# Softmax pieces packed two to a position, aggregation lag cut from 12 to 10, and ScalarE's edge-phase work reordered

A Trainium2 kernel in raw Bass, reviewed for correctness before it was run.

## The reference

~~~python
import numpy as np
import jax
import jax.numpy as jnp
def _softmax(x, axis=-1):
    return jax.nn.softmax(x, axis=axis)
def _gelu(x):
    return jax.nn.gelu(x, approximate=True)
def _silu(x):
    return jax.nn.silu(x)
def _sigmoid(x):
    return jax.nn.sigmoid(x)
def _layernorm(x, axis=-1, eps=1e-05):
    m = jnp.mean(x, axis=axis, keepdims=True)
    v = jnp.var(x, axis=axis, keepdims=True)
    return (x - m) / jnp.sqrt(v + eps)
def _scatter_add(tgt, idx, src, axis=0):
    return tgt.at[idx].add(src)
def _segment_sum(src, seg, n):
    return jax.ops.segment_sum(src, seg, n)
kernel_name = 'mk_gnn_resnorm_d1_gnn_r8_9a40d8'
def setup_inputs(seed: int=0):
    np.random.seed(seed)
    _w = jnp.asarray
    def _rec_inputs():
        import jax
        import jax.numpy as jnp
        _gk = jax.random.key(seed)
        x = -0.0004942 + 1 * jax.random.normal(jax.random.fold_in(_gk, 1), (6250, 128), jnp.float32)
        src = jax.random.randint(jax.random.fold_in(_gk, 2), (100000,), 0, 6250, jnp.int32)
        dst = jax.random.randint(jax.random.fold_in(_gk, 3), (100000,), 0, 6250, jnp.int32)
        _o = jnp.argsort(dst, stable=True)
        src = src[_o]
        dst = dst[_o]
        edge_type_6 = jax.random.randint(jax.random.fold_in(_gk, 12), (100000,), 0, 6, jnp.int32)
        node_type_3 = jax.random.randint(jax.random.fold_in(_gk, 13), (6250,), 0, 3, jnp.int32)
        return (x, src, dst, edge_type_6, node_type_3)
    x, src, dst, edge_type_6, node_type_3 = _rec_inputs()
    def _L0_gnn_setup():
        import jax, jax.numpy as jnp
        import numpy as np
        N, E, D_IN, H, HD = (3750, 30000, 128, 4, 32)
        NT, ET, L = (3, 6, 5)
        D = H * HD
        def typed_linear(x, types, W):
            out = jnp.zeros((x.shape[0], W.shape[-1]), x.dtype)
            for t in range(W.shape[0]):
                out = out + jnp.where((types == t)[:, None], x @ W[t], jnp.float32(0.0))
            return out
        def typed_linear_heads(xe, types, W):
            out = jnp.zeros(xe.shape, xe.dtype)
            for t in range(W.shape[1]):
                yt = jnp.einsum('ehd,hdo->eho', xe, W[:, t])
                out = out + jnp.where((types == t)[:, None, None], yt, jnp.float32(0.0))
            return out
        def hgt_conv(x, src, dst, ntype, etype, Wk, Wq, Wv, Wa, pri, att, msg, skip):
            n = x.shape[0]
            k = typed_linear(x, ntype, Wk).reshape(n, H, HD)
            q = typed_linear(x, ntype, Wq).reshape(n, H, HD)
            v = typed_linear(x, ntype, Wv).reshape(n, H, HD)
            kw = typed_linear_heads(k[src], etype, att)
            a = jnp.sum(kw * q[dst], axis=-1) * pri[:, etype].T / np.float32(np.sqrt(HD))
            amax = jax.ops.segment_max(a, dst, num_segments=n)
            amax = jnp.where(jnp.isfinite(amax), amax, jnp.float32(0.0))
            ae = jnp.exp(a - amax[dst])
            w = ae / jax.ops.segment_sum(ae, dst, num_segments=n)[dst]
            m = typed_linear_heads(v[src], etype, msg) * w[:, :, None]
            h = jax.ops.segment_sum(m, dst, num_segments=n).reshape(n, D)
            h = typed_linear(h, ntype, Wa)
            alpha = jax.nn.sigmoid(skip)[ntype][:, None]
            return h * alpha + x * (jnp.float32(1.0) - alpha)
        key = jax.random.key(seed)
        ks = jax.random.split(key, 12)
        s_in = np.float32(1.0 / np.sqrt(D_IN))
        s_d = np.float32(1.0 / np.sqrt(D))
        s_hd = np.float32(1.0 / np.sqrt(HD))
        return dict(x=jax.random.normal(ks[0], (N, D_IN), jnp.float32), Wk=jax.random.normal(ks[1], (L, NT, D_IN, D), jnp.float32) * s_in, Wq=jax.random.normal(ks[2], (L, NT, D_IN, D), jnp.float32) * s_in, Wv=jax.random.normal(ks[3], (L, NT, D_IN, D), jnp.float32) * s_in, Wa=jax.random.normal(ks[4], (L, NT, D, D), jnp.float32) * s_d, rel_pri=jnp.ones((L, H, ET), jnp.float32), rel_att=jax.random.normal(ks[5], (L, H, ET, HD, HD), jnp.float32) * s_hd, rel_msg=jax.random.normal(ks[6], (L, H, ET, HD, HD), jnp.float32) * s_hd, skip=jnp.ones((L, NT), jnp.float32), src=jax.random.randint(ks[7], (E,), 0, N, jnp.int32), dst=jax.random.randint(ks[8], (E,), 0, N, jnp.int32), ntype=jax.random.randint(ks[9], (N,), 0, NT, jnp.int32), etype=jax.random.randint(ks[10], (E,), 0, ET, jnp.int32))
    _L0_gnn_all = _L0_gnn_setup()
    _L0_gnn_in = {k: v for k, v in _L0_gnn_all.items() if k in ('Wk', 'Wq', 'Wv', 'Wa', 'rel_pri', 'rel_att', 'rel_msg', 'skip')}
    del _L0_gnn_all
    return {'x': x, 'src': src, 'dst': dst, 'edge_type_6': edge_type_6, 'node_type_3': node_type_3, 'L0_gnn_Wk': _L0_gnn_in['Wk'], 'L0_gnn_Wq': _L0_gnn_in['Wq'], 'L0_gnn_Wv': _L0_gnn_in['Wv'], 'L0_gnn_Wa': _L0_gnn_in['Wa'], 'L0_gnn_rel_pri': _L0_gnn_in['rel_pri'], 'L0_gnn_rel_att': _L0_gnn_in['rel_att'], 'L0_gnn_rel_msg': _L0_gnn_in['rel_msg'], 'L0_gnn_skip': _L0_gnn_in['skip']}
def reference(x, src, dst, edge_type_6, node_type_3, L0_gnn_Wk, L0_gnn_Wq, L0_gnn_Wv, L0_gnn_Wa, L0_gnn_rel_pri, L0_gnn_rel_att, L0_gnn_rel_msg, L0_gnn_skip):
    import jax
    import jax.numpy as jnp
    def _L0_gnn_ref(x, Wk, Wq, Wv, Wa, rel_pri, rel_att, rel_msg, skip, src, dst, ntype, etype):
        import jax, jax.numpy as jnp
        import numpy as np
        N, E, D_IN, H, HD = (3750, 30000, 128, 4, 32)
        NT, ET, L = (3, 6, 5)
        D = H * HD
        def typed_linear(x, types, W):
            out = jnp.zeros((x.shape[0], W.shape[-1]), x.dtype)
            for t in range(W.shape[0]):
                out = out + jnp.where((types == t)[:, None], x @ W[t], jnp.float32(0.0))
            return out
        def typed_linear_heads(xe, types, W):
            out = jnp.zeros(xe.shape, xe.dtype)
            for t in range(W.shape[1]):
                yt = jnp.einsum('ehd,hdo->eho', xe, W[:, t])
                out = out + jnp.where((types == t)[:, None, None], yt, jnp.float32(0.0))
            return out
        def hgt_conv(x, src, dst, ntype, etype, Wk, Wq, Wv, Wa, pri, att, msg, skip):
            n = x.shape[0]
            k = typed_linear(x, ntype, Wk).reshape(n, H, HD)
            q = typed_linear(x, ntype, Wq).reshape(n, H, HD)
            v = typed_linear(x, ntype, Wv).reshape(n, H, HD)
            kw = typed_linear_heads(k[src], etype, att)
            a = jnp.sum(kw * q[dst], axis=-1) * pri[:, etype].T / np.float32(np.sqrt(HD))
            amax = jax.ops.segment_max(a, dst, num_segments=n)
            amax = jnp.where(jnp.isfinite(amax), amax, jnp.float32(0.0))
            ae = jnp.exp(a - amax[dst])
            w = ae / jax.ops.segment_sum(ae, dst, num_segments=n)[dst]
            m = typed_linear_heads(v[src], etype, msg) * w[:, :, None]
            h = jax.ops.segment_sum(m, dst, num_segments=n).reshape(n, D)
            h = typed_linear(h, ntype, Wa)
            alpha = jax.nn.sigmoid(skip)[ntype][:, None]
            return h * alpha + x * (jnp.float32(1.0) - alpha)
        h = x
        for l in range(L):
            h = hgt_conv(h, src, dst, ntype, etype, Wk[l], Wq[l], Wv[l], Wa[l], rel_pri[l], rel_att[l], rel_msg[l], skip[l])
        return h
    x = _layernorm(x + _L0_gnn_ref(x, L0_gnn_Wk, L0_gnn_Wq, L0_gnn_Wv, L0_gnn_Wa, L0_gnn_rel_pri, L0_gnn_rel_att, L0_gnn_rel_msg, L0_gnn_skip, src, dst, node_type_3, edge_type_6), axis=-1)
    return x
_drawn_inputs = setup_inputs
def setup_inputs(seed=0):
    import zlib
    import numpy as np
    out = dict(_drawn_inputs(seed))
    spreads = {'L0_gnn_rel_pri': (1.0, 0.6), 'L0_gnn_skip': (1.0, 0.6)}
    factors = {'L0_gnn_Wk': 8.0,
     'L0_gnn_Wq': 8.0,
     'L0_gnn_Wv': 8.0,
     'L0_gnn_Wa': 8.0,
     'L0_gnn_rel_att': 8.0,
     'L0_gnn_rel_msg': 8.0}
    for name, (base, spread) in spreads.items():
        noise = np.random.default_rng([zlib.crc32(name.encode()), seed]).standard_normal(out[name].shape)
        drawn = base * np.exp(spread * noise) if base else spread * noise
        out[name] = jnp.asarray(drawn.astype(out[name].dtype))
    for name, factor in factors.items():
        out[name] = (out[name] * factor).astype(out[name].dtype)
    return out
~~~

## The kernel before

This version passed the check below.

Parts that the change does not touch are left out, as marked.

~~~python
from contextlib import ExitStack
import concourse.bass as bass
from concourse import mybir
F32 = mybir.dt.float32
BF16 = mybir.dt.bfloat16
I32 = mybir.dt.int32
ALU = mybir.AluOpType
ACT = mybir.ActivationFunctionType
AX = mybir.AxisListType.X
P = 128
N, E, D, H, HD = 6250, 100000, 128, 4, 32
NT, ET, L = 3, 6, 5
TILES = -(-N // P)
LAST = N - (TILES - 1) * P
CHUNKS = -(-E // P)
CB = -(-CHUNKS // P)
STEPS = CHUNKS + TILES - 1
QUADS = -(-STEPS // 4)
SP_ = 4 * QUADS
BS, BQ = 32, 8
BLOCKS = QUADS // BQ
assert BLOCKS * BQ == QUADS and BS * H == P and BS == 4 * BQ
RING = 2 * BQ
LAG = BQ + 4
ITERS = (QUADS - 2 * RING) // RING
assert QUADS == 2 * RING + ITERS * RING
TU = 8
TN = 13
TNS = -(-TILES // TN)
assert TN >= 8
TITERS = (TILES - 1 - 2 * TU) // TU
assert TILES == 2 * TU + TITERS * TU + 1
ROW = 2 * D
AW = D + H
BIG = 1.5e38
NO_DST = 30000.0
EPS = 1e-5
R4 = D // 32
def gnn(nc, x, src, dst, etype, ntype, Wk, Wq, Wv, Wa, pri, att, msg, skip, out):
    table = nc.dram_tensor("table", (TILES * P * ET, ROW), F32, kind="Internal").ap()
    table_tiles = table.rearrange("(t p e) c -> t p (e c)", p=P, e=ET)
    with ExitStack() as ctx:
        def sb(name, shape, dt=F32):
            return ctx.enter_context(nc.sbuf_tensor(name, shape, dt))
        def sem(name):
            return ctx.enter_context(nc.semaphore(name))
        ps = ctx.enter_context(nc.psum_tensor("ps", [P, 8, 512], F32))
        psf = ps[:].rearrange("p b c -> p (b c)")
        ident = sb("ident", [P, P])
        identb = sb("identb", [P, P], BF16)
        iota_n = sb("iota_n", [P, P])
        iota_nb = sb("iota_nb", [P, P], BF16)
        iota_p = sb("iota_p", [P, 1])
        ones = sb("ones", [P, P])
        pick = sb("pick", [P, 2, 4])
        idx = sb("idx", [P, SP_], I32)
        dloc = sb("dloc", [P, SP_])
        tile_of = sb("tile_of", [1, SP_], I32)
        idx_now = sb("idx_now", [P, 2, BS], I32)
        seg_cap = sb("seg_cap", [P, BLOCKS, P + 1], BF16)
        lane_cap = sb("lane_cap", [P, BLOCKS, P], BF16)
        join = sb("join", [H, SP_ + 1], BF16)
        join_fwd = sb("join_fwd", [H, BLOCKS, BS + 1], BF16)
        join_bwd = sb("join_bwd", [H, SP_], BF16)
        same_step = sb("same_step", [P, BS])
        same_head = sb("same_head", [P, H])
        same_headT = sb("same_headT", [H, P])
        cap4 = sb("cap4", [H, H])
        meets = sb("meets", [P, 2, BLOCKS])
        tmask = sb("tmask", [P, TILES, NT])
        alpha = sb("alpha", [P, L, TILES])
        beta = sb("beta", [P, L, TILES])
        zeros = sb("zeros", [P, AW], BF16)
        wk = sb("wk", [P, NT, D])
        wq = sb("wq", [P, NT, D])
        wv = sb("wv", [P, NT, D])
        wa = sb("wa", [P, NT, D])
        attw = sb("attw", [P, ET, D])
        msgw = sb("msgw", [P, ET, D])
        priw = sb("priw", [P, H, ET])
        h = sb("h", [P, TILES, D])
        qn = sb("qn", [P, TILES, D])
        acc_ = sb("acc", [P, TILES + 1, AW])
        acc = acc_[:, 0:TILES, :]
        rows = sb("rows", [P, RING, 4, ROW])
        oh = sb("oh", [P, 2, 4, P], BF16)
        ohT = sb("ohT", [P, 2, 4, P])
        ohf = sb("ohf", [P, 2, 4, P])
        prod = sb("prod", [P, 2, 4 * D])
        wmsg = sb("wmsg", [P, 2, 4, AW])
# ... lines 91 to 106 left out
        def carve(*shape):
# ... lines 108 to 112 left out
            assert off[0] <= RING * 4 * ROW
            return v
        tab = carve(2, ET * ROW).rearrange("p (b e c) -> p b e c", b=2, e=ET)
        hm = carve(2, NT * D).rearrange("p (b t c) -> p b t c", b=2, t=NT)
# ... lines 117 to 128 left out
        s_hm = sem("masked_ready")
        s_tr = sem("transposed")
        s_hmT = sem("masked_transposed")
        s_kvq = sem("kvq_done")
        s_kvT = sem("kv_copied")
        s_qn = sem("q_copied")
        s_tabp = sem("table_products")
        s_tabk = sem("table_k_half")
        s_tabv = sem("table_v_half")
        s_tabst = [sem(f"table_stored{i}") for i in range(2)]
        s_hn = sem("normalised")
        s_g = sem("wa_product")
        s_h = sem("h_updated")
        s_gath = [sem(f"gathered{i}") for i in range(RING)]
        s_oh = [sem(f"onehot_ready{i}") for i in range(2)]
        s_ohp = sem("onehot_transposed")
        s_ohT = sem("onehot_copied")
        s_qe = sem("q_expanded")
        s_dot = sem("dots_done")
        s_wm = sem("weighted_ready")
        s_ohf = sem("onehot32_ready")
        s_agg = sem("summed")
        s_add = sem("accumulated")
        s_smp = sem("softmax_products")
        s_smd = sem("softmax_dve")
        s_sme = sem("exp_done")
        s_act = sem("gates_and_roots")
        s_out = sem("out_stored")
        def positions(eng, body):
            for k in range(RING):
                body(k, k, 0, k // BQ)
            with eng.Fori(0, ITERS) as it:
                for k in range(RING):
                    body(it * RING + (RING + k), k, it + 1, it * 2 + (2 + k // BQ))
            for q in range(QUADS - RING, QUADS + LAG + 1):
                body(q, q % RING, q // RING, q // BQ)
        def tiles(eng, body):
            for k in range(TU):
                body(k, k % 2, k // 2)
            with eng.Fori(0, TITERS) as it:
                for k in range(TU):
                    body(it * TU + (TU + k), k % 2, it * (TU // 2) + (TU + k) // 2)
            for k in range(TILES - TU - 1, TILES):
                body(k, k % 2, k // 2)
        def stores_before(l, b, pair):
            return (l * (TILES - TILES // 2 if b == 0 else TILES // 2) + pair) * 16
        def at(i, n=1):
            return bass.ds(i, n)
        def tiles_of(q, engine):
            _, ts = nc.values_load_multi_w_load_instructions(
                tile_of[0:1, at(4 * q, 4)], engines=[engine], min_val=0, max_val=TILES - 1,
                skip_runtime_bounds_check_because="a step's tile counts the tiles 1..TILES-1 that began before it")
            return ts
        def is_first(v, n=1):
            return isinstance(v, int) and v < n
        def beyond(v, total=QUADS):
            return isinstance(v, int) and v >= total
        def summed(q):
            a = q - LAG
            return None if is_first(a, 0) or beyond(a) else a
        def piece(slot, n):
            k = slot % BQ
            return (None, None) if k > 3 or is_first(n) or beyond(n - 1, BLOCKS) else (k, n - 1)
        def is_last(v, total):
            return isinstance(v, int) and v == total - 1
        def hold(eng, semaphore, value):
            eng.wait_ge(semaphore, value)
            eng.sem_inc(s_held, 1)
        def end_phase(eng, number):
            eng.drain().then_inc(s_phase, 1)
            hold(eng, s_phase, 5 * number)
        PER = 3
        def number(l, k):
            return 2 + l * PER + k
        def layers(eng, edges_, output_, project_, last=None):
            end_phase(eng, 1)
            project_(0, 0)
            end_phase(eng, 2)
            def one(l):
                edges_(l)
                end_phase(eng, number(l, 1))
                output_(l)
                end_phase(eng, number(l, 2))
            with eng.Fori(0, L - 1) as l:
                one(l)
                project_(l + 1, 1)
                end_phase(eng, number(l, 3))
            one(L - 1)
            if last:
                last()
        def tr_base(l, out_):
            return l * (2 * TILES) + (TILES if out_ else 0)
        SM = 4
        raw_dst = flat[:, 8192:8192 + CB * P]
        dst_f = flat[:, 8192 + CB * P:8192 + 2 * CB * P]
        step_dst = flat[:, 8192 + 2 * CB * P:8192 + 2 * CB * P + SP_]
        raw_src = flat[:, 11264:11264 + CB * P]
        idx_f = flat[:, 11264 + CB * P:11264 + 2 * CB * P]
        iota_s = flat[:, 13312:13312 + SP_]
        step_chunk = flat[:, 13312 + SP_:13312 + 2 * SP_]
        def prep_arrays():
            return ((dst_f.rearrange("p (k c) -> p k c", k=CB), 0),
                    (idx_f.rearrange("p (k c) -> p k c", k=CB), 1))
        def prep_sel(kb):
            return flat[:, 1024 + kb * SP_:1024 + (kb + 1) * SP_]
        def prep_dst():
            return step_dst
        block = ctx.enter_context(nc.Block())
        @block.sync
        def _(sp):
            full = (E // P) // P
            rest = E // P - full * P
            tail = E - (E // P) * P
            for a, b in ((dst, 0), (src, 1), (etype, 2)):
                v = (raw_dst, raw_src, flat[:, 0:CB * P])[b]
                v = v.bitcast(I32).rearrange("p (k c) -> p k c", k=CB)
                sp.wait_ge(s_pool0, 3)
                sp.dma_start(v[:, 0:full, :], a[0:full * P * P].rearrange("(k p c) -> p k c", p=P, c=P)
                             ).then_inc(s_load, 16)
                sp.dma_start(v[0:rest, full, :],
                             a[full * P * P:(full * P + rest) * P].rearrange("(p c) -> p c", c=P)
                             ).then_inc(s_load, 16)
                sp.dma_start(v[rest:rest + 1, full, 0:tail],
# ... lines 252 to 275 left out
            WN = 16 * (3 * R4 + 2 * H + 1)
# ... lines 277 to 286 left out
            def project_(l, later):
# ... lines 288 to 293 left out
                for b in range(2):
                    n = TILES - TILES // 2 if b == 0 else TILES // 2
                    hold(sp, s_tabst[b], l * (n * 16) + n * 16)
            sp.wait_ge(s_pool0, 3)
# ... lines 298 to 311 left out
        def _(pool):
# ... lines 313 to 338 left out
            def edges_(l):
                def body(q, slot, use, n):
                    if beyond(q):
                        return
                    if not is_first(q, RING):
                        hold(pool, s_wm, l * QUADS + q - (RING - 1))
                    half = slot // BQ
                    if slot % BQ == 0:
                        pool.tensor_copy(idx_now[:, half, :], idx[:, at(4 * q, BS)])
                        pool.drain()
                    for j in range(4):
                        c = 4 * (slot % BQ) + j
                        pool.indirect_dma_start(
                            out=rows[:, slot, j, :], out_offset=None, in_=table,
                            in_offset=bass.IndirectOffsetOnAxis(ap=idx_now[:, half, c:c + 1], axis=0)
                        ).then_inc(s_gath[slot], 16)
                positions(pool, body)
            def output_(l):
# ... lines 357 to 375 left out
        def _(pe):
# ... lines 377 to 401 left out
            for a, v in enumerate((acc_, qn)):
                pe.wait_ge(s_pre, 5 + a)
                v = v[:].rearrange("p t c -> p (t c)")
                for n in range(BLOCKS):
                    pe.transpose(psf[:, n * P:(n + 1) * P], v[:, n * P:(n + 1) * P], ident[:])
                if a == 0:
                    pe.matmul(ps[:, 7, 0:BLOCKS], prod[:, 1, P:2 * P], dloc[:, 0:BLOCKS * BS:BS], start=True, stop=True)
                pe.drain().then_inc(s_prepe, 1)
            def turn(l, out_):
                def go(t, b):
                    pe.wait_ge(s_hm, tr_base(l, out_) + t + 1)
# ... lines 413 to 416 left out
                    last.then_inc(s_tr, 1)
                return go
            def project_(l, later):
                go = turn(l, 0)
                def products(t, b):
                    if not is_first(t):
# ... lines 423 to 455 left out
            def output_(l):
                go = turn(l, 1)
                def body(t, b, pair):
                    if is_first(t):
# ... lines 460 to 470 left out
            def edges_(l):
                def turn_onehot(q, b, pair):
                    pe.wait_ge(s_oh[b], l * (QUADS // 2) + pair + 1)
                    if not is_first(q):
                        pe.wait_ge(s_ohT, l * QUADS + q)
                    pb = ps[:, 0, :].bitcast(BF16)
                    for j in range(4):
                        last = pe.transpose(pb[:, j * P:(j + 1) * P], oh[:, b, j, :], identb[:])
                    last.then_inc(s_ohp, 1)
                def softmax_piece(k, n, par):
                    g = l * (SM * BLOCKS) + SM * n
                    if k == 0:
                        if not is_first(n):
                            hold(pe, s_smd, g)
                        hold(pe, s_dot, l * QUADS + BQ * n + BQ)
                        pe.transpose(ps[:, 1, 0:P], score[:, par, :], ident[:]).then_inc(s_smp, 1)
                    if k == 1:
                        hold(pe, s_smd, g + 1)
                        pe.matmul(ps[0:H, 1, 0:2 * BS], same_head[:], ends[:].rearrange("p e s -> p (e s)"),
                                  start=True, stop=True).then_inc(s_smp, 1)
                    if k == 2:
                        hold(pe, s_smd, g + 2)
                        pe.matmul(ps[:, 1, 2 * BS:4 * BS], same_headT[:], carry[:].rearrange("p e s -> p (e s)"),
                                  start=True, stop=True).then_inc(s_smp, 1)
                    if k == 3:
                        hold(pe, s_sme, l * BLOCKS + n + 1)
                        pe.transpose(ps[:, 1, P:2 * P], aT[:], ident[:])
                        pe.matmul(ps[:, 1, 2 * P:2 * P + H], ones[0:H, :], fade4[:, 1, :],
                                  start=True, stop=True).then_inc(s_smp, 1)
                def body(q, slot, use, n):
                    b = slot % 2
                    if is_first(q):
                        turn_onehot(0, 0, 0)
                    if not beyond(q + 1):
                        turn_onehot(q + 1, 1 - b, use * (RING // 2) + (slot + 1) // 2)
                    if not beyond(q):
                        ts = tiles_of(q, mybir.EngineType.PE)
                        pe.wait_ge(s_ohT, l * QUADS + q + 1)
                        if not is_first(q, 2):
                            pe.wait_ge(s_dot, l * QUADS + q - 1)
                        for j in range(4):
                            last = pe.matmul(ps[:, 2 + b, j * P:(j + 1) * P], ohT[:, b, j, :],
                                             qn[:, at(ts[j]), :].rearrange("p a c -> p (a c)"),
                                             start=True, stop=True)
                        last.then_inc(s_qe, 1)
                    a = summed(q)
                    if a is not None:
                        ta = tiles_of(a, mybir.EngineType.PE)
                        pe.wait_ge(s_ohf, l * QUADS + a + 1)
                        pe.wait_ge(s_wm, l * QUADS + a + 1)
                        if not is_first(a, 2):
                            pe.wait_ge(s_add, l * QUADS + a - 1)
                        for i in range(2):
                            bank = ps[:, 4 + 2 * b + i, :]
                            pe.matmul(bank[:, AW:2 * AW], identb[:], zeros[:], start=True, stop=True)
                            pe.matmul(bank[:, 0:AW], ohf[:, b, 2 * i, :], wmsg[:, b, 2 * i, :],
                                      start=False, stop=True, skip_group_check=True)
                            on = nc.s_assert_within(
                                ta[2 * i + 1] - ta[2 * i], 0, 1,
                                skip_runtime_bounds_check_because="a step moves on by one tile at most")
                            last = pe.matmul(bank[:, at(on * AW, AW)],
                                             ohf[:, b, 2 * i + 1, :], wmsg[:, b, 2 * i + 1, :],
                                             start=False, stop=True, skip_group_check=True)
                        last.then_inc(s_agg, 1)
                    k, m = piece(slot, n)
                    if k is not None:
                        softmax_piece(k, m, 1 - slot // BQ)
                positions(pe, body)
            layers(pe, edges_, output_, project_)
        @block.scalar
        def _(act):
            def copied(l, out_):
                def body(t, b, pair):
                    act.wait_ge(s_tr, tr_base(l, out_) + t + 1)
                    if not is_first(t, 2):
                        act.wait_ge(s_g if out_ else s_kvq, l * TILES + t - 1)
                    act.copy(hmT[:, b].rearrange("p a c -> p (a c)"), ps[:, b, 0:NT * P]).then_inc(s_hmT, 1)
                return body
            def project_(l, later):
                turned = copied(l, 0)
                def v_half(t, b, pair):
                    act.wait_ge(s_tabp, l * TILES + t + 1)
                    if not is_first(t, 2):
                        act.wait_ge(s_tabst[b], stores_before(l, b, pair))
                    act.copy(tab[:, b, :, D:ROW].rearrange("p (k e) c -> p k e c", k=2),
                             ps[:, 6:8, 0:3 * D].rearrange("p k (e c) -> p k e c", e=3)).then_inc(s_tabv, 1)
                def body(t, b, pair):
                    if is_first(t):
                        turned(0, 0, 0)
                    if not is_last(t, TILES):
                        turned(t + 1, 1 - b, None)
                    act.wait_ge(s_kvq, l * TILES + t + 1)
                    if not is_first(t, 2):
                        act.wait_ge(s_tabp, l * TILES + t - 1)
                    act.copy(kvT[:, b].rearrange("p a c -> p (a c)"), ps[:, 2 + b, 0:2 * P]).then_inc(s_kvT, 1)
                    if not is_first(t):
                        v_half(t - 1, 1 - b, pair - 1 + b)
                    if is_last(t, TILES):
                        v_half(t, b, pair)
                tiles(act, body)
            def edges_(l):
                squares = prod[:, 1, :].bitcast(BF16).rearrange("p (u c) -> p u c", u=2)
                def onehot(out_, q, b, turn, used=None):
                    if isinstance(q, int):
                        act.drain()
                    for j in range(4):
                        act.activation(squares[:, turn % 2, j * P:(j + 1) * P], iota_n[:], ACT.Square,
                                       bias=dloc[:, at(4 * q + j)], scale=-1.0)
                    act.drain()
                    if used is not None:
                        act.wait_ge(s_agg, used)
                    return act.activation(out_[:, b].rearrange("p s c -> p (s c)"), squares[:, turn % 2, :],
                                          ACT.Relu, bias=ones[:, 0:1], scale=-1.0)
                def body(q, slot, use, n):
                    b = slot % 2
                    turn = 3 * (slot // 2)
                    if is_first(q):
                        onehot(oh, 0, 0, 1).then_inc(s_oh[0], 1)
                    if not beyond(q):
                        act.wait_ge(s_ohp, l * QUADS + q + 1)
                        if not is_first(q, 2):
                            act.wait_ge(s_qe, l * QUADS + q - 1)
                        act.copy(ohT[:, b].rearrange("p s c -> p (s c)"),
                                 ps[:, 0, :].bitcast(BF16)[:, 0:4 * P]).then_inc(s_ohT, 1)
                    k, m = piece(slot, n)
                    if k == 3:
                        act.wait_ge(s_smd, l * (SM * BLOCKS) + SM * m + 3)
                        act.activation(fade4[:, 1, :], fade4[:, 0, :], ACT.Exp)
                        act.activation(aT[:], aT[:], ACT.Exp).then_inc(s_sme, 1)
                    if b == 0 and not beyond(q + 2):
                        onehot(oh, q + 2, b, turn).then_inc(s_oh[b], 1)
                    a = summed(q + 1)
                    if a is not None:
                        onehot(ohf, a, 1 - b, turn + 1 + b, None if is_first(a, 2) else l * QUADS + a - 1).then_inc(s_ohf, 1)
                positions(act, body)
            act.wait_ge(s_load, 16 * 12)
            act.activation(beta[:, :, 0:NT], alpha[:, :, 0:NT], ACT.Exp, scale=-1.0).then_inc(s_act, 1)
            def last():
                act.wait_ge(s_smd, L * SM * BLOCKS + 1)
                act.activation(prod[:, 0, 0:TILES], prod[:, 1, 0:TILES], ACT.Sqrt).then_inc(s_act, 1)
            layers(act, edges_, lambda l: tiles(act, copied(l, 1)), project_, last)
        @block.vector
        def _(dve):
            f2 = "p a b c -> p (a b c)"
            half = SP_ // 2
            dve.wait_ge(s_pool0, 4)
            dve.tensor_scalar(ident[:], iota_n[:], iota_p[:], None, ALU.is_equal)
            dve.tensor_scalar(identb[:], iota_n[:], iota_p[:], None, ALU.is_equal)
            for e, lane in enumerate((0, P - 1)):
                dve.tensor_scalar(pick[:, e, :], iota_p[:].broadcast_to((P, 4)), float(lane), None, ALU.is_equal)
            dve.wait_ge(s_load, 16 * 12)
            (dstf, _), (idxf, _) = prep_arrays()
            dve.tensor_copy(dstf, raw_dst.bitcast(I32).rearrange("p (k c) -> p k c", k=CB))
            dve.scalar_tensor_tensor(
                out=idxf, in0=raw_src.bitcast(I32).rearrange("p (k c) -> p k c", k=CB),
                scalar=float(ET), in1=flat[:, 0:CB * P].bitcast(I32).rearrange("p (k c) -> p k c", k=CB),
                op0=ALU.mult, op1=ALU.add)
            dve.drain()
            scratch = wmsg[:].rearrange(f2)[:, 0:CB * P]
            for t in range(1, TILES):
                dve.tensor_scalar(scratch.rearrange("p (k c) -> p k c", k=CB), dstf, float(P * t), None,
                                  ALU.is_lt, ALU.add, accum_out=prod[:, 0, t:t + 1])
                if t < TILES - 1:
                    dve.drain()
            dve.drain().then_inc(s_pre, 1)
            T1 = TILES - 1
            whole = prod[0:T1, 1, 0:1].bitcast(I32)
            rank = prod[0:T1, 1, 1:2]
            dve.wait_ge(s_prepe, 1)
            dve.tensor_copy(whole, ps[0:T1, 0, 0:1])
            dve.drain()
            dve.tensor_scalar(whole, whole, 7, None, ALU.arith_shift_right)
            dve.drain()
            dve.tensor_scalar(rank, whole, float(CHUNKS - 1), None, ALU.min)
            dve.drain()
            dve.tensor_tensor(rank, rank, iota_p[0:T1, :], ALU.add)
            dve.drain()
            dve.tensor_scalar(wmsg[:].rearrange(f2)[0:T1, 0:SP_], iota_s[0:T1, :], rank, None, ALU.is_gt)
            dve.drain().then_inc(s_pre, 1)
            def two(v):
                return v.rearrange("p (k c) -> p k c", k=2)
            dve.wait_ge(s_prepe, 2)
            dve.tensor_copy(two(tile_of[:]), ps[0:1, 0:2, 0:half])
            dve.tensor_tensor(two(step_chunk), two(iota_s), ps[:, 0:2, 0:half], ALU.subtract)
            dve.drain()
            for kb in range(CB):
                dve.tensor_scalar(prep_sel(kb), step_chunk, float(-P * kb), iota_p[:], ALU.add, ALU.is_equal)
            dve.drain().then_inc(s_pre, 1)
            dve.wait_ge(s_prepe, 3)
            dve.tensor_copy(two(prep_dst()), ps[:, 2:4, 0:half])
            dve.tensor_copy(two(idx[:]), ps[:, 4:6, 0:half])
            dve.drain()
            dve.scalar_tensor_tensor(out=two(dloc[:]), in0=ps[:, 0:2, 0:half], scalar=float(-P),
                                     in1=two(prep_dst()), op0=ALU.mult, op1=ALU.add)
            def repeated(v):
                return v[:, 0:4 * QUADS].rearrange("p (s h) -> p s h", h=1).broadcast_to((P, 4 * QUADS, H))
            dstr, dlocr = (v[:].rearrange("p t c -> p (t c)")[:, 0:BLOCKS * P].rearrange("p (s h) -> p s h", h=H)
                           for v in (acc_, qn))
            dve.tensor_scalar(prod[:, 1, P:2 * P], ones[:], ident[:, 0:1], None, ALU.mult)
# ... lines 670 to 673 left out
            def to_cap(o, v):
                return dve.tensor_scalar(o, v, 2 * BIG, -BIG, ALU.mult, ALU.add)
            dve.wait_ge(s_prepe, 4)
            first = flat[0:H, 0:SP_]
# ... lines 678 to 691 left out
            def by_block(v):
                return v[:, 0:4 * QUADS].rearrange("p (n s) -> p n s", s=BS)
            dve.tensor_tensor(join_fwd[:, :, 1:BS + 1], by_block(one), by_block(join), ALU.min)
            dve.tensor_tensor(join_bwd[:], one, join[:, 1:SP_ + 1], ALU.min)
            NB = BLOCKS * P
# ... lines 697 to 700 left out
            dve.tensor_copy(key, in_psum)
            dve.tensor_scalar(meets[:, 0, :], ps[:, 7, 0:BLOCKS], iota_p[:], None, ALU.is_equal)
            dve.drain().then_inc(s_pre, 1)
            dve.tensor_scalar(meets[:, 1, :], meets[:, 0, :], -1.0, 1.0, ALU.mult, ALU.add)
# ... lines 705 to 785 left out
            def edges_(l):
                def onehot(q, b):
                    for j in range(4):
                        last = dve.tensor_scalar(oh[:, b, j, :], iota_nb[:], dloc[:, at(4 * q + j)], None,
                                                 ALU.is_equal)
                    return last
                def softmax_piece(k, n, par):
                    g = l * (SM * BLOCKS) + SM * n
                    def maxima():
                        dve.tensor_tensor_scan(mT[:], seg_now[:, 0:P], mT[:], -BIG, ALU.min, ALU.max)
# ... lines 796 to 842 left out
                            out=fade[:], in0=ps[:, 1, 2 * P:2 * P + H],
                            scalar=meets[:, 0, at(n)], in1=meets[:, 1, at(n)].broadcast_to((P, H)),
                            op0=ALU.mult, op1=ALU.add)
                    dve.drain().then_inc(s_smd, 1)
                def body(q, slot, use, n):
                    b = slot % 2
                    a = summed(q)
                    if is_first(q):
                        onehot(1, 1).then_inc(s_oh[1], 1)
                        dve.memset(acc_[:], 0.0)
                        dve.drain()
                    if a is not None:
                        aslot = (slot + RING - LAG) % RING
                        w = weight[:, aslot // BQ, (aslot % BQ) * 4 * H:(aslot % BQ + 1) * 4 * H].rearrange(
                            "p (s h) -> p s h", h=H)
                        if not is_first(a, 2):
                            dve.wait_ge(s_agg, l * QUADS + a - 1)
                        dve.tensor_tensor(
                            wmsg[:, b, :, 0:D].rearrange("p s (h c) -> p s h c", h=H),
                            rows[:, aslot, :, D:ROW].rearrange("p s (h c) -> p s h c", h=H),
                            w.rearrange("p s (h c) -> p s h c", c=1).broadcast_to((P, 4, H, HD)), ALU.mult)
                        dve.tensor_copy(wmsg[:, b, :, D:AW], w).then_inc(s_wm, 1)
                    if b == 1 and not beyond(q + 2):
                        dve.wait_ge(s_ohp, l * QUADS + q + 1)
                        onehot(q + 2, b).then_inc(s_oh[b], 1)
                    c = summed(q - 1)
                    if c is not None:
                        ts = tiles_of(c, mybir.EngineType.DVE)
                    def add_window(i):
                        if c is not None:
                            window = acc_[:, at(ts[2 * i], 2), :].rearrange("p a c -> p (a c)")
                            dve.tensor_tensor(window, window, ps[:, 4 + 2 * (1 - b) + i, 0:2 * AW], ALU.add)
                    if not beyond(q):
                        dve.wait_ge(s_qe, l * QUADS + q + 1)
                        dve.wait_ge(s_gath[slot], (l * (QUADS // RING) + use) * 64 + 64)
                        dve.tensor_tensor(prod[:, 0, :].rearrange("p (s c) -> p s c", s=4),
                                          ps[:, 2 + b, :].rearrange("p (s c) -> p s c", s=4),
                                          rows[:, slot, :, 0:D], ALU.mult)
                    if c is not None:
                        dve.wait_ge(s_agg, l * QUADS + c + 1)
                    add_window(0)
                    dve.drain()
                    if not beyond(q):
                        dve.tensor_reduce(score[:, slot // BQ, (slot % BQ) * 4 * H:(slot % BQ + 1) * 4 * H
                                                ].rearrange("p (s h) -> p s h", h=H),
                                          prod[:, 0, :].rearrange("p (s h c) -> p s h c", s=4, h=H),
                                          AX, ALU.add).then_inc(s_dot, 1)
                    add_window(1)
                    if c is None:
                        dve.drain()
                    else:
                        dve.drain().then_inc(s_add, 1)
                    if a is not None and aslot % BQ == 0 and not is_first(a):
                        t0 = tiles_of(a, mybir.EngineType.DVE)[0]
                        msgs = acc[:, at(t0), 0:D].rearrange("p a (h c) -> p (a h) c", h=H)
                        exps = acc[:, at(t0), D:AW].rearrange("p a h -> p (a h)")
                        dve.tensor_tensor(msgs, msgs, fade[:].rearrange("p (h c) -> p h c", c=1
                                                                       ).broadcast_to((P, H, HD)), ALU.mult)
                        dve.tensor_tensor(exps, exps, fade[:], ALU.mult)
                        dve.drain()
                    k, m = piece(slot, n)
                    if k is not None:
                        softmax_piece(k, m, 1 - slot // BQ)
                positions(dve, body)
            def last():
                xin = flat[:, 0:TILES * D].rearrange("p (t c) -> p t c", t=TILES)
                stat = prod[:, 1, 0:TILES]
                bc = stat.rearrange("p (t c) -> p t c", c=1).broadcast_to((P, TILES, D))
                dve.wait_ge(s_x, 64)
                dve.tensor_tensor(h[:, 0:TILES - 1, :], h[:, 0:TILES - 1, :], xin[:, 0:TILES - 1, :], ALU.add)
                dve.tensor_tensor(h[0:LAST, TILES - 1, :], h[0:LAST, TILES - 1, :], xin[0:LAST, TILES - 1, :], ALU.add)
                dve.drain()
                dve.tensor_reduce(stat, h[:], AX, ALU.add)
                dve.drain()
                dve.tensor_scalar(stat, stat, 1.0 / D, None, ALU.mult)
                dve.drain()
                dve.tensor_tensor(h[:], h[:], bc, ALU.subtract)
                dve.drain()
                dve.tensor_tensor(acc[:, :, 0:D], h[:], h[:], ALU.mult)
                dve.drain()
                dve.tensor_reduce(stat, acc[:, :, 0:D], AX, ALU.add)
                dve.drain()
                dve.tensor_scalar(stat, stat, 1.0 / D, EPS, ALU.mult, ALU.add)
                dve.drain().then_inc(s_smd, 1)
                dve.wait_ge(s_act, 2)
                dve.reciprocal(stat, prod[:, 0, 0:TILES])
                dve.drain()
                dve.tensor_tensor(h[:], h[:], bc, ALU.mult)
                dve.drain().then_inc(s_h, 1)
            layers(dve, edges_, output_, project_, last)
_INS = ['x', 'src', 'dst', 'edge_type_6', 'node_type_3', 'L0_gnn_Wk', 'L0_gnn_Wq', 'L0_gnn_Wv', 'L0_gnn_Wa',
        'L0_gnn_rel_pri', 'L0_gnn_rel_att', 'L0_gnn_rel_msg', 'L0_gnn_skip']
def kernel(**inputs):
    import numpy as _np
    import concourse.bacc as _bacc
    from concourse import mybir as _mybir
    from concourse.bass_utils import run_bass_kernel_spmd as _run
    nc = _bacc.Bacc("TRN2", target_bir_lowering=False, num_devices=1)
    arrays, args = {}, []
    for name in _INS:
        a = _np.ascontiguousarray(inputs[name])
        arrays[f"in_{name}"] = a
        args.append(nc.dram_tensor(f"in_{name}", a.shape, _mybir.dt.from_np(a.dtype), kind="ExternalInput").ap())
    args.append(nc.dram_tensor("out_0", (N, D), _mybir.dt.float32, kind="ExternalOutput").ap())
    gnn(nc, *args)
    r = _run(nc, [arrays], core_ids=[0])
    return r.results[0]["out_0"]
~~~

## The change

The change shortens the software pipeline of the edge phase. Each block's four softmax pieces now run two per position, at the first two positions of the next block, so weights are ready two positions sooner and `LAG` falls from `BQ + 4` to `BQ + 2`. On ScalarE the fp32 one-hot for the aggregation is built before the exponentials and the bf16 one-hot. The one-hot that TensorE's summing needs then need not wait behind the longer softmax round trip. Fewer drain positions remain at the end of each layer, and gathers get more slack in the row ring.

~~~diff
--- before.py
+++ after.py
@@ -20,9 +20,9 @@
 BS, BQ = 32, 8
 BLOCKS = QUADS // BQ
 assert BLOCKS * BQ == QUADS and BS * H == P and BS == 4 * BQ
 RING = 2 * BQ
-LAG = BQ + 4
+LAG = BQ + 2
 ITERS = (QUADS - 2 * RING) // RING
 assert QUADS == 2 * RING + ITERS * RING
 TU = 8
 TN = 13
@@ -185,11 +185,11 @@
             return isinstance(v, int) and v >= total
         def summed(q):
             a = q - LAG
             return None if is_first(a, 0) or beyond(a) else a
-        def piece(slot, n):
+        def pieces(slot, n):
             k = slot % BQ
-            return (None, None) if k > 3 or is_first(n) or beyond(n - 1, BLOCKS) else (k, n - 1)
+            return () if k > 1 or is_first(n) or beyond(n - 1, BLOCKS) else ((2 * k, n - 1), (2 * k + 1, n - 1))
         def is_last(v, total):
             return isinstance(v, int) and v == total - 1
         def hold(eng, semaphore, value):
             eng.wait_ge(semaphore, value)
@@ -531,10 +531,9 @@
                             last = pe.matmul(bank[:, at(on * AW, AW)],
                                              ohf[:, b, 2 * i + 1, :], wmsg[:, b, 2 * i + 1, :],
                                              start=False, stop=True, skip_group_check=True)
                         last.then_inc(s_agg, 1)
-                    k, m = piece(slot, n)
-                    if k is not None:
+                    for k, m in pieces(slot, n):
                         softmax_piece(k, m, 1 - slot // BQ)
                 positions(pe, body)
             layers(pe, edges_, output_, project_)
         @block.scalar
@@ -591,18 +590,17 @@
                         if not is_first(q, 2):
                             act.wait_ge(s_qe, l * QUADS + q - 1)
                         act.copy(ohT[:, b].rearrange("p s c -> p (s c)"),
                                  ps[:, 0, :].bitcast(BF16)[:, 0:4 * P]).then_inc(s_ohT, 1)
-                    k, m = piece(slot, n)
-                    if k == 3:
+                    a = summed(q + 1)
+                    if a is not None:
+                        onehot(ohf, a, 1 - b, turn + 1 + b, None if is_first(a, 2) else l * QUADS + a - 1).then_inc(s_ohf, 1)
+                    for m in [m for k, m in pieces(slot, n) if k == 3]:
                         act.wait_ge(s_smd, l * (SM * BLOCKS) + SM * m + 3)
                         act.activation(fade4[:, 1, :], fade4[:, 0, :], ACT.Exp)
                         act.activation(aT[:], aT[:], ACT.Exp).then_inc(s_sme, 1)
                     if b == 0 and not beyond(q + 2):
                         onehot(oh, q + 2, b, turn).then_inc(s_oh[b], 1)
-                    a = summed(q + 1)
-                    if a is not None:
-                        onehot(ohf, a, 1 - b, turn + 1 + b, None if is_first(a, 2) else l * QUADS + a - 1).then_inc(s_ohf, 1)
                 positions(act, body)
             act.wait_ge(s_load, 16 * 12)
             act.activation(beta[:, :, 0:NT], alpha[:, :, 0:NT], ACT.Exp, scale=-1.0).then_inc(s_act, 1)
             def last():
@@ -899,10 +897,9 @@
                         dve.tensor_tensor(msgs, msgs, fade[:].rearrange("p (h c) -> p h c", c=1
                                                                        ).broadcast_to((P, H, HD)), ALU.mult)
                         dve.tensor_tensor(exps, exps, fade[:], ALU.mult)
                         dve.drain()
-                    k, m = piece(slot, n)
-                    if k is not None:
+                    for k, m in pieces(slot, n):
                         softmax_piece(k, m, 1 - slot // BQ)
                 positions(dve, body)
             def last():
                 xin = flat[:, 0:TILES * D].rearrange("p (t c) -> p t c", t=TILES)
~~~

## The check

The check is the build for the chip, then a run in the instruction-level simulator with its race detector on. The run must end, and the outputs must be finite and agree with the reference within bounds. The ways it can end:

A. it passes
B. a data race: two accesses to the same memory (SBUF, PSUM or DRAM) that nothing orders, a PSUM bank conflict among them
C. a semaphore race: a wait that different increments can meet, or an increment or clear that is not ordered with a wait and can change what the wait sees
D. deadlock or hang: instructions wait on each other for ever, whether the build finds the cycle, the simulator stops, or the run times out
E. NaN or inf turns up in an output or on the way
F. wrong values: finite, but they differ from the reference by more than the check allows
G. a read of memory that was never written or still holds another tile's data, or an access out of bounds
H. the build refuses the kernel: no space, an operand or instruction that the hardware rules do not allow, or a check of the builder such as low-precision accumulation
I. the chip stops the program with an error

## The review, before the run

Constants: `QUADS` = 208, `BLOCKS` = 26, `RING` = 16, `ITERS` = 11, `LAG` = 10.

**Trip counts, safe.** `positions` now ends at q = 218. `summed(217)` = 207 is the last aggregation and `summed(q - 1)` at q = 218 is the last add. Block 25's pieces run at q = 208 and 209. For n = 27, `beyond(n - 1, BLOCKS)` gives no pieces. `s_smd` and `s_smp` still rise four times per block.

**Weights and fade, safe.** Pieces 2 and 3 of block m run at q = 8m+9. The first weighted quad, a = 8m, comes at q = 8m+10, with `aslot % BQ == 0` at slots 2 and 10. Fade scaling follows the add of c = a-1 and precedes the add of a. Each `weight` half is last read at q = 8m+1 before its rewrite at 8m+9.

**Ring and parity, safe.** Pool waits for `s_wm` at q-15, which now arrives earlier. `LAG` stays even, so `ohf[:, b]`, `wmsg[:, b]` and banks 4+2b keep their parity.

**Deadlock at q = 8m+9, closed.**
- PE piece 2 needs DVE piece 1 from 8m+8.
- DVE piece 2 needs PE piece 2, ACT's exponentials need DVE piece 2, and PE piece 3 needs `s_sme`.
- ACT has already copied `ohT` for this q. The `ohf` PE uses here came from ACT at q-1, and `oh` for 8m+10 came from ACT at 8m+8. No cycle exists.

**PSUM bank 1, safe.** Every PE write there sits behind `hold(pe, s_smd, ...)` or `s_sme`.

**ACT's `squares` scratch, the place that deserves the least trust.** `onehot` writes `squares[:, turn % 2]` with four Squares, drains, then reads it with a Relu. Its leading drain is only `if isinstance(q, int)`. Inside `Fori`, q is an expression, so two consecutive calls must use different halves. Only then does the later call's middle drain lie between a Relu's read and the next overwrite of that half.

The turn numbers encode this for the old order: `oh` takes `turn`, `ohf` at b = 0 takes `turn + 1`, and `ohf` at b = 1 takes `turn + 2`. With `turn = 3 * (slot // 2)` the halves strictly alternate, and 24 turns per ring keep that across the back edge.

The new code runs `ohf` before `oh` at b = 0 and leaves the turn numbers alone. The halves become:
- slot 0: 1, 0
- slot 1: 0
- slot 2: 0, 1
- slot 3: 1
- slot 4: 1, 0

Every position boundary now reuses the half the previous Relu is reading. Static q = 15 uses half 23 % 2 = 1, and the first loop position, q = 16, starts with `ohf` on half 1.

Between that Relu and the next Squares stand only waits on `s_ohp` and `s_qe` and the `ohT` copy; there is no drain. The waits do not order the Relu indirectly. `s_ohp` ≥ q+1 is met by PE's transpose at its position q-1. PE waits on the previous position's `s_ohf`, or on the previous position's `s_oh` for q+1, only later, at q. The `used` wait on `s_agg` comes after the Squares.

This is a write after read on one engine with no ordering. The engine issues in order, so values would probably survive. However, the kernel drains between dependent instructions throughout, and the only use of the two halves and the static leading drain is to order exactly this pair. That suggests the race detector does not accept program order here. No line closes the suspicion.

**Numerics and shapes.** Accumulation order and access patterns are unchanged.

Chances: A 25%, B 65%, C 2%, D 3%, E 1%, F 2%, G 1%, H 1%, I 0%.

Forecast: B

## The result

The version failed with a data race.

~~~text
RaceCondition: Single-core race (core 0)
WRITE(prod) without proper synchronization with prior op READ(prod) which is Activation instruction #246, but this WRITE is only synchronized with Activation instructions through #245.
Prior Instruction I-15167 : ACT Activation wait:S[summed]>=R[Activation_tmp_15005] out=[dt.float32@ohf_set:[[1024, 128], [1, 512]]] in=[dt.bfloat16@prod_set+1536:[[2048, 128], [1, 512]], dt.float32@ones_set:[[128, 128], [1, 1]], -1, 0] func=ActivationFunctionType.Relu  update:S[onehot32_ready]++1
Current Instruction I-15194 : ACT Activation out=[dt.bfloat16@prod_set+1536:[[2048, 128], [1, 128]]] in=[dt.float32@iota_n_set:[[128, 128], [1, 128]], dt.float32@dloc_set:R[Activation_tmp_15192][[832, 128], [1, 1]], -1, 0] func=ActivationFunctionType.Square 
~~~

## The repair

A later version passed the same check. Against the failing version:

~~~diff
--- before.py
+++ after.py
@@ -585,27 +585,27 @@
                     turn = 3 * (slot // 2)
                     if is_first(q):
                         onehot(oh, 0, 0, 1).then_inc(s_oh[0], 1)
                     if not beyond(q):
                         act.wait_ge(s_ohp, l * QUADS + q + 1)
                         if not is_first(q, 2):
                             act.wait_ge(s_qe, l * QUADS + q - 1)
                         act.copy(ohT[:, b].rearrange("p s c -> p (s c)"),
                                  ps[:, 0, :].bitcast(BF16)[:, 0:4 * P]).then_inc(s_ohT, 1)
-                    a = summed(q + 1)
-                    if a is not None:
-                        onehot(ohf, a, 1 - b, turn + 1 + b, None if is_first(a, 2) else l * QUADS + a - 1).then_inc(s_ohf, 1)
                     for m in [m for k, m in pieces(slot, n) if k == 3]:
                         act.wait_ge(s_smd, l * (SM * BLOCKS) + SM * m + 3)
                         act.activation(fade4[:, 1, :], fade4[:, 0, :], ACT.Exp)
                         act.activation(aT[:], aT[:], ACT.Exp).then_inc(s_sme, 1)
                     if b == 0 and not beyond(q + 2):
                         onehot(oh, q + 2, b, turn).then_inc(s_oh[b], 1)
+                    a = summed(q + 1)
+                    if a is not None:
+                        onehot(ohf, a, 1 - b, turn + 1 + b, None if is_first(a, 2) else l * QUADS + a - 1).then_inc(s_ohf, 1)
                 positions(act, body)
             act.wait_ge(s_load, 16 * 12)
             act.activation(beta[:, :, 0:NT], alpha[:, :, 0:NT], ACT.Exp, scale=-1.0).then_inc(s_act, 1)
             def last():
                 act.wait_ge(s_smd, L * SM * BLOCKS + 1)
                 act.activation(prod[:, 0, 0:TILES], prod[:, 1, 0:TILES], ACT.Sqrt).then_inc(s_act, 1)
             layers(act, edges_, lambda l: tiles(act, copied(l, 1)), project_, last)
         @block.vector
         def _(dve):
~~~

## Which parts matter

Each of these was run through the same check:

- only the part of the repair at lines 594 to 596 (from `a = summed(q + 1)`) of the failing version: deadlocked ("DeadlockException: Deadlock detected! / simulate(): machine quiescent with 5 timeline(s) still parked — deadlock: /   core 0 I-1195: parked on SemWait { wait: SyncWait { sync_type: semaphore, id: 145, ant_name: Some("weighted_ready"), wait_mode: sem_ge_reg, wait_value: None, wait_reg: Some("Pool_tmp_1192") }, receive_overhead_ns: 8 }")
- only the part of the repair at lines 603 to 603 (from `positions(act, body)`) of the failing version: failed with a data race, as before

## Why

**The fault.** ScalarE builds each of its one-hots through a two-half scratch. `onehot` writes four Squares into `squares[:, turn % 2, ...]`, drains, then reads that half with a Relu. Its leading drain exists only under `if isinstance(q, int)`. Inside `Fori`, consecutive calls must therefore alternate halves, so that the next call's middle drain falls between a Relu and the reuse of its half.

The numbers `turn` for `oh`, `turn + 1` for `ohf` at b = 0 and `turn + 2` for `ohf` at b = 1 assume that `oh` runs before `ohf`. The change put `ohf` first and kept the numbers. At every boundary between loop positions, the same half is now used twice running.

**The message, counted out.** With one count per activation or copy:
- The gates' Exp is 1.
- Projection of 49 tiles makes three copies each, 147 in all.
- Edge positions q = 0 to 15 make 16 `ohT` copies, 2 exponentials (q = 9), and 16 one-hots of five instructions: 9 `oh` and 7 `ohf` (q = 9 to 15).

The sum is 1 + 147 + 98 = 246. The last of these is the Relu of q = 15, slot 15. Its `turn` is 21, and 23 % 2 = 1. It reads half 1, which is `prod_set+1536`, and writes `ohf[:, 0]`; its wait uses a register because `l` is a loop variable. All of this agrees with the prior instruction in the message.

The four Squares before it are 242 to 245, and the drain after them explains "through #245". Next come the first loop position's waits and its `ohT` copy, with no drain. Then `ohf` at slot 0 has turn 0 + 1, so its first Square writes half 1 again. That is the reported write. The waits on `s_ohp` and `s_qe` are met by TensorE work that does not depend on that Relu.

**The repair.** It moves the three `ohf` lines back behind the exponentials and `oh`. The loop's halves run 0, 1, 0, 1, 0, 1 over slots 0 to 3, and the first call at q = 16 is `oh` on half 0. Its middle drain covers the Relu of q = 15 before half 1 is rewritten. This is a real ordering, not a silenced check.

**The partial runs.**
- *Deletion alone* removes every increment of `s_ohf`. In code order, TensorE's position 10 reaches `pe.wait_ge(s_ohf, l * QUADS + a + 1)` for a = 0, and the ScalarE call at position 9 that should answer it is gone. So TensorE waits for an increment that no engine makes. VectorE's position 11 has issued the second `s_wm` increment before it waits on `s_qe` for TensorE's position 11. Pool then waits at q = 18 for a third `s_wm`, which fits the printed "weighted_ready" park. ScalarE would stop at position 12, before the loop, so this run does not test the race.
- *Addition alone* keeps the early call and adds a second with the same turn. The half is still reused. The second call also rewrites `ohf` after the first has signalled TensorE, without waiting for that use, which may be a second race. The run raced as before; its instruction pair is not printed, so which pair it reported is not shown.

Both parts are needed because together they are one move. `LAG = BQ + 2`, `pieces` and the two-pieces-per-position loops remain in the passing version and have no part in the fault.

Two other cures follow from the same reasoning, both not run: number `ohf` as `turn` and `oh` as `turn + 1` at b = 0, or make the leading drain unconditional.

## On a chip

Harm is unlikely but not settled: the Trainium skill's "PSUM — Partial Sum Buffer" says that ScalarE's queue is strict FIFO, and in the code a 512-element `ohT` copy always stands between the Relu's read and the overwriting Square. The stale same-engine accesses measured in the skill's "VectorE: DVE Perf Modes" are reads after writes, and nothing shown measures a write after a read on ScalarE.

## The review in hindsight

The review was right in both cause and letter. The deciding step was listing the halves in the new issue order instead of trusting the unchanged turn numbers: "Static q = 15 uses half 23 % 2 = 1, and the first loop position, q = 16, starts with `ohf` on half 1." That is the very pair in the message.

It then closed the escape routes. It noted that the leading drain is skipped when `q` is an expression. It stated that the waits do not order the Relu indirectly, showed this for `s_ohp`, which TensorE meets one position before it waits on that Relu's `s_ohf` or `s_oh`, and noted that the `used` wait comes after the Squares. It gave no working for `s_qe`, which TensorE meets earlier still.

It read the detector's strictness from the kernel's own habit of draining, which was an inference; the run confirmed it. Its statement that `LAG`, the trip counts and the softmax handshakes are safe agrees with the passing version, which keeps them. One sentence is too broad, without effect here: TensorE's first write to PSUM bank 1 in each layer's edge phase, piece 0 of block 0, skips `hold(pe, s_smd, g)` and stands behind the `s_dot` hold and the phase barrier.

## What to carry to other kernels

When calls that share an alternating scratch are reordered, list the buffer index of each call in the new issue order, across loop positions, the entry from the unrolled prologue and the back edge. A parity written for one order may make neighbours collide in another. Where a drain is emitted only for Python-integer indices, check the dynamic loop separately, since the unrolled trips can be protected while the loop is not. In this check, in-order issue on one engine did not count as ordering an overwrite after a read.
